# A change to a kernel

A Trainium2 kernel in Tile. Each change is traced through the code before it is run; then its result is given, and at the end why.

## The inputs

The reference program's inputs, by name, type and shape:

~~~text
x: float32 [3125, 256]
src: int32 [53125]
dst: int32 [53125]
edge_weight: float32 [53125]
L0_gnn_W0: float32 [128, 256]
L0_gnn_b0: float32 [128]
L0_gnn_W1: float32 [128, 128]
L0_gnn_b1: float32 [128]
L0_mix_wq: float32 [256, 256]
L0_mix_wk: float32 [256, 256]
L0_mix_wv: float32 [256, 256]
L0_mix_wo: float32 [256, 256]
L0_mix_bo: float32 [256]
L0_mix_ln_k_g: float32 [64]
L0_mix_ln_k_b: float32 [64]
L0_mix_ln_v_g: float32 [64]
L0_mix_ln_v_b: float32 [64]
L0_ffn_gate_w: float32 [256, 8]
L0_ffn_gate_b: float32 [8]
L0_ffn_w1: float32 [8, 256, 1024]
L0_ffn_b1: float32 [8, 1024]
L0_ffn_w2: float32 [8, 1024, 256]
L0_ffn_b2: float32 [8, 256]
~~~

## The kernel

This version passes the check below.

~~~python
from contextlib import ExitStack
import concourse.bass as bass
import concourse.tile as tile
from concourse import mybir
from concourse.masks import make_identity
from concourse._compat import with_exitstack
FP = mybir.dt.float32
BF = mybir.dt.bfloat16
I32 = mybir.dt.int32
AF = mybir.ActivationFunctionType
ALU = mybir.AluOpType
AX = mybir.AxisListType
PSUM = bass.MemoryType.PSUM
P = 128
N = 3125
D = 256
HD = 128
NE = 53125
NT = 25
NP = NT * P
LAST = N - (NT - 1) * P
SW = 512
STRIPS = [(0, 4), (4, 4), (8, 4), (12, 4), (16, 4), (20, 3), (23, 2)]
EL = 125
EK = NE // EL
EW = 5
NWIN = EK // EW
DUMP = NP * NP
GR = 5
NG = N // GR
GC = 125
NC = NG // GC
SLOT = 128
CA = NP // P
GP = GR * CA
GB = 16
NEXP = 8
CAP = 489
CT = [(j * P, min(P, CAP - j * P)) for j in range((CAP + P - 1) // P)]
F = 1024
FC = F // P
XROWS = NEXP * CAP
FAR = 1 << 20
XW = 2 * D + 2
EPS = 1e-5
FMAX = 3.4028234663852886e38
def rows_all(ap, offset, n):
    return bass.AP(tensor=ap.tensor, offset=ap.offset + offset, ap=[[0, P], [1, n]])
@with_exitstack
def gps_layer(ctx: ExitStack, tc: tile.TileContext, a: dict, out: bass.AP):
    nc = tc.nc
    both = nc.dram_tensor("adj", [2, NP * NP + EW * P, 1], FP, kind="Internal").ap()
    adj = both[0]
    keys = nc.dram_tensor("keys", [NE], FP, kind="Internal").ap()
    xbuf = nc.dram_tensor("xbuf", [XROWS, XW], FP, kind="Internal").ap()
    adj_rows = adj[0 : NP * NP].rearrange("(c r) one -> c (r one)", r=NP)
    const = ctx.enter_context(tc.tile_pool(name="const", bufs=1))
    keep = ctx.enter_context(tc.tile_pool(name="keep", bufs=1))
    small = ctx.enter_context(tc.tile_pool(name="small", bufs=3))
    ps_acc = ctx.enter_context(tc.tile_pool(name="ps_acc", bufs=2, space=PSUM))
    ps_mm = ctx.enter_context(tc.tile_pool(name="ps_mm", bufs=2, space=PSUM))
    def acc(side):
        return ps_acc.tile([P, SW], FP, tag=f"acc{side % 2}", name=f"acc{side % 2}")
    mm_pools = [ps_mm]
    def mm():
        mm_pools.append(mm_pools.pop(0))
        return mm_pools[-1].tile([P, SW], FP, tag="mm", name="mm")
    ident = const.tile([P, P], FP)
    make_identity(nc, ident)
    eps_t = const.tile([P, 1], FP)
    nc.vector.memset(eps_t, EPS)
    xa = keep.tile([P, NT, D], FP, tag="xa", name="xa")
    xn = keep.tile([P, NT, D], FP, tag="xn", name="xn")
    def load_tiles(dst, src, t0, t1):
        full = min(t1, NT - 1)
        if full > t0:
            nc.scalar.dma_start(
                dst[:, t0:full, :], src[t0 * P : full * P, :].rearrange("(t p) d -> p t d", p=P)
            )
        if t1 == NT:
            nc.scalar.dma_start(dst[:LAST, NT - 1, :], src[(NT - 1) * P : N, :])
    def inv_sqrt(dst, var, nt):
        v = small.tile([P, 4], FP, tag="nv", name="nv")[:, :nt]
        h = small.tile([P, 4], I32, tag="nh", name="nh")[:, :nt]
        t = small.tile([P, 4], FP, tag="nt", name="nt")[:, :nt]
        nc.vector.tensor_scalar(v, var, EPS, None, op0=ALU.add)
        nc.vector.tensor_scalar(h, v.bitcast(I32), 1, None, op0=ALU.arith_shift_right)
        nc.vector.tensor_scalar(
            dst.bitcast(I32), h, -1.0, float(0x5F3759DF), op0=ALU.mult, op1=ALU.add
        )
        for _ in range(3):
            nc.vector.scalar_tensor_tensor(t, dst, -0.5, dst, op0=ALU.mult, op1=ALU.mult)
            nc.vector.tensor_tensor(t, t, v, ALU.mult)
            nc.vector.scalar_tensor_tensor(dst, t, 1.5, dst, op0=ALU.add, op1=ALU.mult)
    def layer_norm(dst, src, nt):
        mv = small.tile([P, 4, 2], FP, tag="mv", name="mv")
        for j in range(nt):
            st = small.tile([P, 6], FP, tag="st", name="st")
            nc.vector.bn_stats(st, src[:, j, :])
            nc.vector.bn_aggr(mv[:, j, :], st)
        rs = small.tile([P, 4], FP, tag="rs", name="rs")
        nc.scalar.activation(rs[:, :nt], mv[:, :nt, 1], AF.Sqrt, bias=eps_t, scale=1.0)
        nc.vector.reciprocal(rs[:, :nt], rs[:, :nt])
        for j in range(nt):
            nc.vector.tensor_scalar(
                dst[:, j, :], src[:, j, :], mv[:, j, 0:1], rs[:, j : j + 1],
                op0=ALU.subtract, op1=ALU.mult,
            )
    def transposed(dst, src, nt):
        for d in range(2):
            pt = mm()
            for j in range(nt):
                nc.tensor.transpose(
                    pt[:, j * P : (j + 1) * P], src[:, j, d * P : (d + 1) * P], ident
                )
            nc.scalar.copy(dst[:, d, : nt * P], pt[:, : nt * P])
    def softmax(dst, src, nt, w):
        mx = small.tile([P, 4], FP, tag="mx", name="mx")
        nc.vector.tensor_reduce(mx[:, :nt], src, AX.X, ALU.max)
        nc.vector.tensor_tensor(
            dst, src, mx[:, :nt, None].to_broadcast([P, nt, w]), ALU.subtract
        )
        nc.scalar.activation(dst, dst, AF.Exp)
        sm = small.tile([P, 4], FP, tag="sm", name="sm")
        nc.vector.tensor_reduce(sm[:, :nt], dst, AX.X, ALU.add)
        nc.vector.reciprocal(sm[:, :nt], sm[:, :nt])
        nc.vector.tensor_tensor(
            dst, dst, sm[:, :nt, None].to_broadcast([P, nt, w]), ALU.mult
        )
    def general():
        with ExitStack() as ph:
            build = ph.enter_context(tc.tile_pool(name="g_build", bufs=1))
            wide = ph.enter_context(tc.tile_pool(name="g_wide", bufs=4))
            junk = ph.enter_context(tc.tile_pool(name="g_junk", bufs=2))
            win = ph.enter_context(tc.tile_pool(name="g_win", bufs=4))
            zero = build.tile([P, NP], FP)
            nc.vector.memset(zero, 0.0)
            def key_of(dst, t_src, t_dst):
                ri = build.tile([EL, EK], I32, tag="ri", name="ri")
                ci = build.tile([EL, EK], I32, tag="ci", name="ci")
                nc.sync.dma_start(ri, t_src)
                nc.sync.dma_start(ci, t_dst)
                rf = build.tile([EL, EK], FP, tag="rf", name="rf")
                cf = build.tile([EL, EK], FP, tag="cf", name="cf")
                nc.vector.tensor_copy(rf, ri)
                nc.vector.tensor_copy(cf, ci)
                nc.vector.scalar_tensor_tensor(
                    dst, cf, float(NP), rf, op0=ALU.mult, op1=ALU.add
                )
            key_f = build.tile([EL, EK], FP)
            key_of(key_f, a["src"], a["dst"])
            nc.sync.dma_start(keys.rearrange("(p k) -> p k", k=EK), key_f)
            key_c = build.tile([EL, EK], FP)
            key_of(key_c, a["src_c"], a["dst_c"])
            di = build.tile([EL, EK], I32)
            nc.gpsimd.iota(
                di.rearrange("p (w j) -> p w j", j=EW), pattern=[[0, NWIN], [EL, EW]],
                base=DUMP, channel_multiplier=1,
            )
            to_dump = build.tile([EL, EK], FP)
            nc.vector.tensor_copy(to_dump, di)
            nc.vector.tensor_sub(to_dump, to_dump, key_c)
            ei = build.tile([EL, EW * EL], I32)
            nc.gpsimd.iota(ei, pattern=[[1, EW * EL]], base=0, channel_multiplier=-1)
            later = build.tile([EL, EW * EL], BF)
            nc.vector.tensor_scalar(later, ei, 0.0, None, op0=ALU.is_gt)
            sums = build.tile([EL, EK], FP)
            idx = build.tile([EL, EK], I32)
            for t in range(NT):
                nc.gpsimd.dma_start(adj_rows[t * P : (t + 1) * P, :], zero)
            nc.gpsimd.dma_start(
                adj[NP * NP :].rearrange("(p f) one -> p (f one)", p=P), zero[:, :EW]
            )
            def window(w):
                kb = wide.tile([P, EW * EL], FP, tag="kb", name="kb")
                vb = wide.tile([P, EW * EL], FP, tag="vb", name="vb")
                nc.sync.dma_start(kb, rows_all(keys, w * EW * EL, EW * EL))
                nc.sync.dma_start(vb, rows_all(a["edge_weight"], w * EW * EL, EW * EL))
                seen = win.tile([EL, EW], FP, tag="seen", name="seen")
                for j in range(EW):
                    k = w * EW + j
                    key = key_c[:, k : k + 1]
                    n = (j + 1) * EL
                    jk = junk.tile([EL, EW * EL], FP, tag="jk", name="jk")
                    nc.vector.scalar_tensor_tensor(
                        jk[:, :n], kb[:EL, :n], key, vb[:EL, :n], op0=ALU.is_equal, op1=ALU.mult,
                        accum_out=sums[:, k : k + 1],
                    )
                    n = (EW - j) * EL
                    jb = junk.tile([EL, EW * EL], BF, tag="jb", name="jb")
                    nc.vector.scalar_tensor_tensor(
                        jb[:, :n], kb[:EL, j * EL :], key, later[:, :n], op0=ALU.is_equal,
                        op1=ALU.mult, accum_out=seen[:, j : j + 1],
                    )
                cols = slice(w * EW, (w + 1) * EW)
                nc.vector.scalar_tensor_tensor(
                    seen, seen, 0.0, to_dump[:, cols], op0=ALU.is_gt, op1=ALU.mult
                )
                nc.vector.tensor_add(idx[:, cols], seen, key_c[:, cols])
                for k in range(w * EW, (w + 1) * EW):
                    sc = nc.gpsimd.indirect_dma_start(
                        out=adj,
                        out_offset=bass.IndirectOffsetOnAxis(ap=idx[:, k : k + 1], axis=0),
                        in_=sums[:, k : k + 1],
                        in_offset=None,
                        compute_op=ALU.add,
                    )
                    if k > w * EW:
                        tc.declare_no_dep(
                            sc.ins, group=f"window{w}", reason="cells of a window are distinct"
                        )
                    tc.add_to_no_dep_group(f"window{w}", sc.ins)
            for w in range(NWIN):
                window(w)
    att_scope = ctx.enter_context(ExitStack())
    xt_pool = att_scope.enter_context(tc.tile_pool(name="xt_pool", bufs=1, side="right"))
    xnT = xt_pool.tile([P, 2, NP], FP)
    CH = 5
    def load_part(pool, s, q):
        t0, nt = STRIPS[s]
        c0, w = t0 * P, min(nt * P, N - t0 * P)
        at = pool.tile([P, CH, SW], FP, tag="at", name="at")
        r0, full = q * CH * P, min(CH, (N - q * CH * P) // P)
        nc.sync.dma_start(
            at[:, :full, :w],
            adj_rows[r0 : r0 + full * P, c0 : c0 + w].rearrange("(c p) r -> p c r", p=P),
        )
        if full < CH:
            nc.sync.dma_start(at[:LAST, full, :w], adj_rows[r0 + full * P : N, c0 : c0 + w])
        return at
    def multiply(ps, stationary, s, c, a_rows):
        t0, nt = STRIPS[s]
        w = min(nt * P, N - t0 * P)
        k = P if c < NT - 1 else LAST
        for d in range(len(ps)):
            nc.tensor.matmul(
                ps[d][:, :w], stationary(c, d)[:k], a_rows[:k, :w],
                start=(c == 0), stop=(c == NT - 1),
            )
    def xn_block(c, d):
        return xn[:, c, d * P : (d + 1) * P]
    with ExitStack() as ph:
        build = ph.enter_context(tc.tile_pool(name="build", bufs=1))
        early = ExitStack()
        find = early.enter_context(tc.tile_pool(name="find", bufs=1))
        prep = early.enter_context(tc.tile_pool(name="prep", bufs=NC))
        tab_i = find.tile([EL, EK + 1], I32)
        tab = find.tile([EL, EK + 2], FP)
        nc.sync.dma_start(tab_i[:, :EK], a["dst"])
        nc.sync.dma_start(tab_i[: EL - 1, EK : EK + 1], a["dst"][1:, 0:1])
        nc.vector.memset(tab[:, EK : EK + 1], 1e9)
        nc.vector.memset(xa[:, NT - 1, :], 0.0)
        load_tiles(xa, a["x"], 0, 4)
        load_tiles(xa, a["x"], 4, NT)
        fi = find.tile([P, 1], I32)
        nc.gpsimd.iota(fi, pattern=[[0, 1]], base=0, channel_multiplier=EK)
        ti = find.tile([P, NG], I32)
        nc.gpsimd.iota(ti, pattern=[[GR, NG]], base=0, channel_multiplier=0)
        gi = find.tile([P, NC], I32)
        nc.gpsimd.iota(gi, pattern=[[GR * GC, NC]], base=0, channel_multiplier=GR)
        si = find.tile([P, P], I32)
        nc.gpsimd.iota(si, pattern=[[1, P]], base=0, channel_multiplier=0)
        thr = find.tile([P, NG], FP)
        nc.vector.tensor_copy(thr, ti)
        g_thr = build.tile([P, NC], FP)
        nc.vector.tensor_copy(g_thr, gi)
        steps_f = build.tile([P, P], FP)
        nc.vector.tensor_copy(steps_f, si)
        ones_f = find.tile([P, EK], FP)
        nc.vector.memset(ones_f, 1.0)
        nc.vector.tensor_copy(tab[:, :EK], tab_i[:, :EK])
        nc.vector.tensor_copy(tab[: EL - 1, EK : EK + 1], tab_i[: EL - 1, EK : EK + 1])
        nc.vector.tensor_copy(tab[:, EK + 1 :], fi[:EL])
        part = find.tile([EL, NG], FP)
        nc.vector.tensor_scalar(part, thr[:EL], tab[:, EK : EK + 1], None, op0=ALU.is_le)
        nc.vector.scalar_tensor_tensor(
            part, thr[:EL], tab[:, 0:1], part, op0=ALU.is_gt, op1=ALU.mult
        )
        start = find.tile([GC, NC], FP)
        lt = find.tile([GC, EK], FP)
        first = find.tile([GC, NC], FP)
        for c in range(NC):
            p = mm()
            nc.tensor.matmul(
                p[:GC, : EK + 2], part[:, c * GC : (c + 1) * GC], tab, start=True, stop=True
            )
            nc.vector.scalar_tensor_tensor(
                lt, p[:GC, :EK], g_thr[:GC, c : c + 1], ones_f[:GC], op0=ALU.is_lt,
                op1=ALU.mult, accum_out=start[:, c : c + 1],
            )
            nc.vector.tensor_copy(first[:, c : c + 1], p[:GC, EK + 1 : EK + 2])
        some = find.tile([GC, NC], FP)
        nc.vector.tensor_scalar(some, g_thr[:GC], 0.0, None, op0=ALU.is_gt)
        nc.vector.tensor_tensor(start, start, some, ALU.mult)
        nc.vector.tensor_add(start, start, first)
        nc.vector.tensor_scalar(
            start, start, float(NE - SLOT), 0.0, op0=ALU.min, op1=ALU.max
        )
        start_i = find.tile([GC, NC], I32)
        nc.vector.tensor_copy(start_i, start)
        sources, targets = (
            a[x].rearrange("p (k one) -> (p k) one", one=1) for x in ("src", "dst")
        )
        weights = a["edge_weight"].rearrange("(e one) -> e one", one=1)
        edge = build.tile([P, 4, NG], FP)
        matched = find.tile([GC, NC], FP)
        runs = []
        for c in range(NC):
            q = prep.tile([GC, 4, SLOT], FP, tag="q", name="q")
            ends = prep.tile([GC, 2, SLOT], I32, tag="ends", name="ends")
            for dst, of in (
                (ends[:, 0, :], sources), (ends[:, 1, :], targets), (q[:, 3, :], weights)
            ):
                nc.gpsimd.indirect_dma_start(
                    out=dst,
                    out_offset=None,
                    in_=of,
                    in_offset=bass.IndirectOffsetOnAxis(ap=start_i[:, c : c + 1], axis=0),
                )
            runs.append((q, ends))
        for s in range(len(STRIPS)):
            t0, nt = STRIPS[s]
            c0, w = t0 * P, nt * P
            layer_norm(xn[:, t0 : t0 + nt, :], xa[:, t0 : t0 + nt, :], nt)
            transposed(xnT[:, :, c0 : c0 + w], xn[:, t0 : t0 + nt, :], nt)
        for c, (q, ends) in enumerate(runs):
            cut = prep.tile([GC, 2, SLOT], I32, tag="cut", name="cut")
            nc.vector.tensor_scalar(
                cut[:, 0, :], ends[:, 0, :], 7, None, op0=ALU.arith_shift_right
            )
            nc.vector.tensor_scalar(
                cut[:, 1, :], ends[:, 0, :], 127, None, op0=ALU.bitwise_and
            )
            nc.vector.tensor_tensor(
                q[:, 0, :], ends[:, 1, :], g_thr[:GC, c : c + 1].to_broadcast([GC, SLOT]),
                ALU.subtract,
            )
            nc.vector.tensor_copy(q[:, 1:3, :], cut)
            hit = prep.tile([GC, SLOT], FP, tag="hit", name="hit")
            nc.vector.tensor_scalar(hit, q[:, 0, :], float(GR) - 0.5, None, op0=ALU.is_lt)
            nc.vector.scalar_tensor_tensor(
                hit, q[:, 0, :], -0.5, hit, op0=ALU.is_gt, op1=ALU.mult,
                accum_out=matched[:, c : c + 1],
            )
            pt = mm()
            for i in range(4):
                nc.tensor.transpose(
                    pt[:, i * GC : (i + 1) * GC], q[:, i, :], ident[:GC, :GC]
                )
            nc.scalar.copy(
                edge[:, :, c * GC : (c + 1) * GC],
                pt[:, : 4 * GC].rearrange("p (i g) -> p i g", g=GC),
            )
        total = mm()
        nc.tensor.matmul(total[:1, :NC], ones_f[:GC, 0:1], matched, start=True, stop=True)
        found = find.tile([1, 1], FP)
        nc.vector.tensor_reduce(found, total[:1, :NC], AX.X, ALU.add)
        found_i = keep.tile([1, 1], I32, tag="found", name="found")
        nc.vector.tensor_copy(found_i, found)
        early.close()
        side_i = keep.tile([1, 1], I32, tag="side", name="side")
        nc.vector.tensor_scalar(side_i, found, float(NE), None, op0=ALU.is_lt)
        found_v = nc.values_load(found_i[0:1, 0:1], min_val=0, max_val=NE)
        with tc.If(found_v < NE):
            general()
        side = nc.sync.value_load(side_i[0:1, 0:1], min_val=0, max_val=1)
        ps_b = ph.enter_context(tc.tile_pool(name="ps_b", bufs=2, space=PSUM))
        sel = ph.enter_context(tc.tile_pool(name="sel", bufs=3))
        stage = ph.enter_context(tc.tile_pool(name="stage", bufs=2))
        first_a = ph.enter_context(tc.tile_pool(name="first_a", bufs=2))
        ps_0 = [acc(0) for _ in range(2)]
        def batch(g0):
            ng = min(GB, NG - g0)
            row, blk, cell, val = (edge[:, i, g0 : g0 + ng, None] for i in range(4))
            in_row = sel.tile([P, GB, GR], FP, tag="in_row", name="in_row")[:, :ng]
            nc.vector.tensor_tensor(
                in_row, steps_f[:, None, :GR].to_broadcast([P, ng, GR]),
                row.to_broadcast([P, ng, GR]), ALU.is_equal,
            )
            nc.vector.tensor_tensor(in_row, in_row, val.to_broadcast([P, ng, GR]), ALU.mult)
            in_blk = sel.tile([P, GB, CA], FP, tag="in_blk", name="in_blk")[:, :ng]
            nc.vector.tensor_tensor(
                in_blk, steps_f[:, None, :CA].to_broadcast([P, ng, CA]),
                blk.to_broadcast([P, ng, CA]), ALU.is_equal,
            )
            lhs = sel.tile([P, GB, GR, CA], FP, tag="lhs", name="lhs")[:, :ng]
            nc.vector.tensor_tensor(
                lhs, in_row[:, :, :, None].to_broadcast([P, ng, GR, CA]),
                in_blk[:, :, None, :].to_broadcast([P, ng, GR, CA]), ALU.mult,
            )
            rhs = sel.tile([P, GB, P], FP, tag="rhs", name="rhs")[:, :ng]
            nc.vector.tensor_tensor(
                rhs, steps_f[:, None, :].to_broadcast([P, ng, P]),
                cell.to_broadcast([P, ng, P]), ALU.is_equal,
            )
            st = stage.tile([P, GB, P], FP, tag="st", name="st_rows")
            for j0 in range(0, ng, 4):
                nj = min(4, ng - j0)
                p = ps_b.tile([P, SW], FP, tag="b", name="b") if j0 % 8 else acc(1)
                for j in range(nj):
                    nc.tensor.matmul(
                        p[:GP, j * P : (j + 1) * P], lhs[:, j0 + j], rhs[:, j0 + j],
                        start=True, stop=True,
                    )
                nc.scalar.copy(
                    st[:GP, j0 : j0 + nj, :],
                    p[:GP, : nj * P].rearrange("p (g b) -> p g b", b=P),
                )
            rows = both[bass.ds(side, 1), g0 * GP * P : (g0 + ng) * GP * P, :].rearrange(
                "two (g p b) one -> p g (two b one)", p=GP, b=P
            )
            nc.sync.dma_start(rows[:112], st[:112, :ng, :])
            nc.sync.dma_start(rows[112:GP], st[112:GP, :ng, :])
        ready = []
        done = 0
        per = CH * P // GR // GB
        for w in range(0, NG, GB):
            batch(w)
            b = w // GB
            if b % per == 1 and b > per:
                q = b // per - 1
                at = load_part(first_a, 0, q)
                ready += [(q * CH + i, at[:, i, :]) for i in range(CH)]
            if ready and b % 2:
                c, rows = ready.pop(0)
                multiply(ps_0, xn_block, 0, c, rows)
        at = load_part(first_a, 0, NT // CH - 1)
        ready += [(NT - CH + i, at[:, i, :]) for i in range(CH)]
        for c, rows in ready:
            multiply(ps_0, xn_block, 0, c, rows)
    w0T = const.tile([P, 2, HD], FP)
    nc.sync.dma_start(w0T, a["w0T"].rearrange("(c p) n -> p c n", p=P))
    w1T = const.tile([P, HD], FP)
    nc.sync.dma_start(w1T, a["w1T"])
    b0 = const.tile([P, 1], FP)
    nc.sync.dma_start(b0, a["b0"].rearrange("(p one) -> p one", one=1))
    b1 = const.tile([P, HD], FP)
    nc.sync.dma_start(b1, rows_all(a["b1"], 0, HD))
    gate_w = const.tile([P, 2, NEXP], FP)
    nc.sync.dma_start(gate_w, a["gate_w"].rearrange("(c p) n -> p c n", p=P))
    gate_b = const.tile([P, NEXP], FP)
    nc.sync.dma_start(gate_b, rows_all(a["gate_b"], 0, NEXP))
    f_b1 = const.tile([P, NEXP, FC], FP)
    nc.sync.dma_start(f_b1, a["f_b1"].rearrange("p (e f) -> p e f", f=FC))
    ones = const.tile([P, P], FP)
    nc.vector.memset(ones, 1.0)
    gate_c = const.tile([P, 2, NEXP], FP)
    pm = mm()
    for d in range(2):
        nc.tensor.matmul(pm[:, :NEXP], ones, gate_w[:, d, :], start=(d == 0), stop=(d == 1))
    nc.vector.scalar_tensor_tensor(
        gate_c, pm[:, None, :NEXP].to_broadcast([P, 2, NEXP]), -1.0 / D, gate_w,
        op0=ALU.mult, op1=ALU.add,
    )
    ri = const.tile([P, P], I32)
    nc.gpsimd.iota(ri, pattern=[[1, P]], base=0, channel_multiplier=-1)
    upto = const.tile([P, P], FP)
    nc.vector.tensor_scalar(upto, ri, 0.0, None, op0=ALU.is_ge)
    pi = const.tile([P, NEXP], I32)
    nc.gpsimd.iota(pi, pattern=[[-1, NEXP]], base=NEXP, channel_multiplier=0)
    rev = const.tile([P, NEXP], FP)
    nc.vector.tensor_copy(rev, pi)
    qi = const.tile([1, NEXP], I32)
    nc.gpsimd.iota(qi, pattern=[[CAP, NEXP]], base=-1, channel_multiplier=0)
    run = const.tile([P, NEXP], FP)
    nc.vector.memset(run, 0.0)
    nc.vector.tensor_copy(run[:1, :], qi)
    tok = const.tile([P, NT], I32)
    nc.gpsimd.iota(tok, pattern=[[P, NT]], base=0, channel_multiplier=1)
    s_idx = const.tile([P, NT], I32)
    gnn = ctx.enter_context(ExitStack())
    hold = gnn.enter_context(tc.tile_pool(name="hold", bufs=1))
    apool = gnn.enter_context(tc.tile_pool(name="apool", bufs=4))
    zpool = gnn.enter_context(tc.tile_pool(name="zpool", bufs=2))
    g_pool = att_scope.enter_context(tc.tile_pool(name="g_pool", bufs=1, side="right"))
    g = g_pool.tile([P, NT, HD], FP)
    att = att_scope.enter_context(tc.tile_pool(name="att", bufs=1, side="right"))
    w_kv = att.tile([P, 2, 2 * D], FP)
    w_q = att.tile([P, 2, D], FP)
    w_o = att.tile([P, 2, D], FP)
    ln_g = att.tile([P, 8, 64], FP)
    ln_b = att.tile([P, 8, 64], FP)
    b_o = att.tile([P, D], FP)
    kvT = att.tile([P, 2, P], FP)
    kvo = att.tile([P, 2, D], FP)
    w_mix = att.tile([P, 2, D], FP)
    nc.scalar.dma_start(w_kv, a["wkv"].rearrange("(c p) n -> p c n", p=P))
    nc.scalar.dma_start(w_q, a["wq"].rearrange("(c p) n -> p c n", p=P))
    nc.scalar.dma_start(w_o, a["woT"].rearrange("(c p) n -> p c n", p=P))
    nc.scalar.dma_start(b_o, rows_all(a["bo"], 0, D))
    for i, (gain, bias) in enumerate((("ln_k_g", "ln_k_b"), ("ln_v_g", "ln_v_b"))):
        for dst, name in ((ln_g, gain), (ln_b, bias)):
            v = a[name]
            nc.scalar.dma_start(
                dst[:, 4 * i : 4 * i + 4, :],
                bass.AP(tensor=v.tensor, offset=v.offset, ap=[[0, P], [0, 4], [1, 64]]),
            )
    nc.vector.memset(kvT, 0.0)
    kvp = att_scope.enter_context(tc.tile_pool(name="kvp", bufs=2, side="right"))
    hT = hold.tile([P, 2, NP], FP)
    nc.vector.memset(hT[:, :, N:], 0.0)
    empty = hold.tile([P, XW], FP)
    nc.vector.memset(empty, 0.0)
    nc.vector.memset(empty[:, 2 * D + 1 : 2 * D + 2].bitcast(I32), NP)
    n = NEXP * CAP // P
    nc.gpsimd.dma_start(
        xbuf[: n * P, :].rearrange("(p t) d -> p t d", p=P),
        empty[:, None, :].to_broadcast([P, n, XW]),
    )
    nc.gpsimd.dma_start(xbuf[n * P :, :], empty[: NEXP * CAP - n * P, :])
    def spmm(s, stationary, n, between=lambda i: None):
        ps = [acc(s) for _ in range(n)]
        for q in range(NT // CH):
            at = load_part(apool, s, q)
            for i in range(CH):
                multiply(ps, stationary, s, q * CH + i, at[:, i, :])
            between(s * (NT // CH) + q)
        return ps
    ps_kv = att_scope.enter_context(tc.tile_pool(name="ps_kv", bufs=1, space=PSUM))
    pk = [ps_kv.tile([P, P], FP, tag=f"kv{hp}", name=f"pk{hp}") for hp in range(2)]
    def kv_tile(t):
        pkv = mm()
        for d in range(2):
            nc.tensor.matmul(
                pkv, xnT[:, d, t * P : (t + 1) * P], w_kv[:, d, :],
                start=(d == 0), stop=(d == 1),
            )
        p3 = pkv.rearrange("p (h d) -> p h d", d=64)
        mean = small.tile([P, 8], FP, tag="kmean", name="kmean")
        nc.vector.tensor_reduce(mean, p3, AX.X, ALU.add)
        nc.vector.tensor_scalar_mul(mean, mean, 1.0 / 64.0)
        kv = kvp.tile([P, 8, 64], FP, tag="kv", name="kv")
        nc.vector.tensor_tensor(
            kv, p3, mean[:, :, None].to_broadcast([P, 8, 64]), ALU.subtract
        )
        sq = kvp.tile([P, 8, 64], FP, tag="sq", name="sq")
        nc.scalar.activation(sq, kv, AF.Square, scale=0.125)
        rs = small.tile([P, 8], FP, tag="krs", name="krs")
        nc.vector.tensor_reduce(rs, sq, AX.X, ALU.add)
        nc.scalar.activation(rs, rs, AF.Sqrt, bias=eps_t, scale=1.0)
        nc.vector.reciprocal(rs, rs)
        nc.vector.tensor_tensor(kv, kv, rs[:, :, None].to_broadcast([P, 8, 64]), ALU.mult)
        nc.vector.tensor_tensor(kv, kv, ln_g, ALU.mult)
        nc.vector.tensor_tensor(kv, kv, ln_b, ALU.add)
        n = P if t < NT - 1 else LAST
        for hp in range(2):
            nc.tensor.matmul(
                pk[hp], kv[:n, 4 + 2 * hp : 6 + 2 * hp, :], kv[:n, 2 * hp : 2 * hp + 2, :],
                start=(t == 0), stop=(t == NT - 1),
            )
    def mix_weights():
        for hp in range(2):
            for s in range(2):
                r = slice(64 * s, 64 * s + 64)
                nc.vector.tensor_scalar_mul(kvT[r, hp, r], pk[hp][r, r], 1.0 / N)
        for hp in range(2):
            p = mm()
            nc.tensor.matmul(p[:, :D], kvT[:, hp, :], w_o[:, hp, :], start=True, stop=True)
            nc.vector.tensor_copy(kvo[:, hp, :], p[:, :D])
        for i in range(2):
            p = mm()
            for hp in range(2):
                nc.tensor.matmul(
                    p[:, :D], w_q[:, hp, i * P : (i + 1) * P], kvo[:, hp, :],
                    start=(hp == 0), stop=(hp == 1),
                )
            nc.vector.tensor_copy(w_mix[:, i, :], p[:, :D])
    def mix_tiles(t0, nt):
        p = mm()
        for j in range(nt):
            for d in range(2):
                nc.tensor.matmul(
                    p[:, j * D : (j + 1) * D],
                    xnT[:, d, (t0 + j) * P : (t0 + j + 1) * P], w_mix[:, d, :],
                    start=(d == 0), stop=(d == 1),
                )
        x = xa[:, t0 : t0 + nt, :]
        nc.vector.tensor_tensor(
            x, x, p[:, : nt * D].rearrange("p (t d) -> p t d", d=D), ALU.add
        )
        nc.vector.tensor_tensor(x, x, b_o[:, None, :].to_broadcast([P, nt, D]), ALU.add)
    steps = []
    for t in range(NT):
        steps.append(lambda t=t: kv_tile(t))
    steps += [mix_weights] + [None] * 2
    steps += [lambda t=t: mix_tiles(t, min(2, NT - t)) for t in range(0, NT, 2)]
    def beside(i):
        if i < len(steps) and steps[i]:
            steps[i]()
    for s, (t0, nt) in enumerate(STRIPS):
        c0, w = t0 * P, min(nt * P, N - t0 * P)
        ps = spmm(s, xn_block, 2, lambda i: beside(i - NT // CH)) if s else ps_0
        nc.vector.tensor_copy(hT[:, 0, c0 : c0 + w], ps[0][:, :w])
        nc.scalar.copy(hT[:, 1, c0 : c0 + w], ps[1][:, :w])
        pg = mm()
        for j in range(nt):
            for d in range(2):
                nc.tensor.matmul(
                    pg[:, j * HD : (j + 1) * HD],
                    hT[:, d, c0 + j * P : c0 + (j + 1) * P], w0T[:, d, :],
                    start=(d == 0), stop=(d == 1),
                )
        nc.vector.tensor_copy(
            g[:, t0 : t0 + nt, :], pg[:, : nt * HD].rearrange("p (t d) -> p t d", d=HD)
        )
    late = keep.tile([P, NT, D], FP, tag="xn", name="late")
    s0, h_hi = late[:, :, :HD], late[:, :, HD:]
    def padded(p, t0, nt, func, **how):
        w = min(nt * P, N - t0 * P)
        zT = zpool.tile([P, SW], FP, tag="zT", name="zT")
        if w < nt * P:
            nc.vector.memset(zT[:, w : nt * P], 0.0)
        nc.scalar.activation(zT[:, :w], p[:, :w], func, **how)
        return zT
    for s, (t0, nt) in enumerate(STRIPS):
        (p,) = spmm(s, lambda c, d: g[:, c, :], 1, lambda i: beside(i + (len(STRIPS) - 1) * NT // CH))
        zT = padded(p, t0, nt, AF.Identity, bias=b0, scale=1.0)
        pz = mm()
        for j in range(nt):
            nc.tensor.transpose(
                pz[:, j * P : (j + 1) * P], zT[:, j * P : (j + 1) * P], ident
            )
        softmax(
            s0[:, t0 : t0 + nt, :], pz[:, : nt * P].rearrange("p (t d) -> p t d", d=HD), nt, HD
        )
        lo = zpool.tile([P, 4, HD], FP, tag="lo", name="lo")
        for j in range(0, nt, 2):
            m = min(2, nt - j)
            t = t0 + j
            pt = mm()
            for i in range(m):
                for d in range(2):
                    nc.tensor.transpose(
                        pt[:, i * D + d * P : i * D + (d + 1) * P],
                        hT[:, d, (t + i) * P : (t + i + 1) * P], ident,
                    )
            h3 = pt[:, : m * D].rearrange("p (t d) -> p t d", d=D)
            nc.scalar.copy(h_hi[:, t : t + m, :], h3[:, :, HD:])
            nc.vector.tensor_tensor(
                lo[:, j : j + m, :], h3[:, :, :HD], s0[:, t : t + m, :], ALU.add
            )
        nc.scalar.activation(lo[:, :nt, :], lo[:, :nt, :], AF.Tanh)
        x = xa[:, t0 : t0 + nt, :HD]
        nc.vector.tensor_tensor(x, x, lo[:, :nt, :], ALU.add)
    att_scope.close()
    mm_pools.append(ctx.enter_context(tc.tile_pool(name="ps_m2", bufs=2, space=PSUM)))
    wts = ctx.enter_context(tc.tile_pool(name="wts", bufs=2, side="right"))
    def expert_weights(e):
        w1 = wts.tile([P, 2, F], FP, tag="w1", name="w1")
        nc.scalar.dma_start(w1, a["f_w1"][e].rearrange("(c p) f -> p c f", p=P))
        w2 = wts.tile([P, FC, D], FP, tag="w2", name="w2")
        nc.scalar.dma_start(w2, a["f_w2"][e].rearrange("(c p) d -> p c d", p=P))
        b2 = wts.tile([P, D], FP, tag="b2", name="b2")
        nc.scalar.dma_start(b2, rows_all(a["f_b2"], e * D, D))
        return w1, w2, b2
    ahead = [expert_weights(e) for e in range(2)]
    strip = gnn.enter_context(tc.tile_pool(name="strip", bufs=2))
    rpool = gnn.enter_context(tc.tile_pool(name="rpool", bufs=3))
    for s, (t0, nt) in enumerate(STRIPS):
        tiles = slice(t0, t0 + nt)
        def st(tag):
            return small.tile([P, 4, NEXP], FP, tag=tag, name=tag)[:, :nt, :]
        def st1(tag):
            return small.tile([P, 4], FP, tag=tag, name=tag)[:, :nt]
        def wide_(v):
            return v[:, :, None].to_broadcast([P, nt, NEXP])
        rows = rpool.tile([P, 4, XW], FP, tag="rows", name="rows")[:, :nt, :]
        x = rows[:, :, D : 2 * D]
        nc.scalar.copy(x[:, :, :HD], xa[:, tiles, :HD])
        nc.gpsimd.tensor_copy(rows[:, :, 2 * D + 1].bitcast(I32), tok[:, tiles])
        stats = small.tile([P, 4, 2, 6], FP, tag="stats", name="stats")
        for j in range(nt):
            nc.vector.bn_stats(stats[:, j, 0, :], x[:, j, :HD])
        (p,) = spmm(s, lambda c, d: s0[:, c, :], 1)
        zT = padded(p, t0, nt, AF.Copy)
        pz = mm()
        for j in range(nt):
            nc.tensor.matmul(
                pz[:, j * HD : (j + 1) * HD], zT[:, j * P : (j + 1) * P], w1T,
                start=True, stop=True,
            )
        s1 = strip.tile([P, 4, HD], FP, tag="s1", name="s1")[:, :nt, :]
        nc.vector.tensor_tensor(
            s1, pz[:, : nt * HD].rearrange("p (t d) -> p t d", d=HD),
            b1[:, None, :].to_broadcast([P, nt, HD]), ALU.add,
        )
        mx = st1("mx1")
        nc.vector.tensor_reduce(mx, s1, AX.X, ALU.max, negate=True)
        sm = st1("sm1")
        for j in range(nt):
            nc.scalar.activation(
                s1[:, j, :], s1[:, j, :], AF.Exp, bias=mx[:, j : j + 1], scale=1.0,
                accum_out=sm[:, j : j + 1],
            )
        nc.vector.reciprocal(sm, sm)
        for j in range(nt):
            nc.vector.scalar_tensor_tensor(
                s1[:, j, :], s1[:, j, :], sm[:, j : j + 1], h_hi[:, t0 + j, :],
                op0=ALU.mult, op1=ALU.add,
            )
        nc.scalar.activation(s1, s1, AF.Tanh)
        nc.vector.tensor_tensor(x[:, :, HD:], xa[:, tiles, HD:], s1, ALU.add)
        xT = strip.tile([P, 2, SW], FP, tag="xT", name="xT")
        transposed(xT, x, nt)
        pg = mm()
        for j in range(nt):
            for d in range(2):
                nc.tensor.matmul(
                    pg[:, j * NEXP : (j + 1) * NEXP], xT[:, d, j * P : (j + 1) * P],
                    gate_c[:, d, :], start=(d == 0), stop=(d == 1),
                )
        mv = small.tile([P, 4, 2], FP, tag="mv", name="mv")[:, :nt, :]
        for j in range(nt):
            nc.vector.bn_stats(stats[:, j, 1, :], x[:, j, HD:])
            nc.vector.bn_aggr(mv[:, j, :], stats[:, j, :, :])
        rs = st1("rs2")
        inv_sqrt(rs, mv[:, :, 1], nt)
        logit = st("logit")
        nc.vector.tensor_tensor(
            logit, pg[:, : nt * NEXP].rearrange("p (t e) -> p t e", e=NEXP), wide_(rs), ALU.mult
        )
        nc.vector.tensor_tensor(
            logit, logit, gate_b[:, None, :].to_broadcast([P, nt, NEXP]), ALU.add
        )
        top = st1("top")
        nc.vector.tensor_reduce(top, logit, AX.X, ALU.max)
        oh = st("oh")
        nc.vector.tensor_tensor(oh, logit, wide_(top), ALU.is_ge)
        nc.vector.tensor_tensor(oh, oh, rev[:, None, :].to_broadcast([P, nt, NEXP]), ALU.mult)
        first = st1("first")
        nc.vector.tensor_reduce(first, oh, AX.X, ALU.max)
        nc.vector.tensor_tensor(oh, oh, wide_(first), ALU.is_equal)
        pp = mm()[:, : nt * NEXP]
        p3 = pp.rearrange("p (t e) -> p t e", e=NEXP)
        nc.tensor.matmul(
            pp, ones, run[:, None, :].to_broadcast([P, nt, NEXP]), start=True, stop=False
        )
        for j in range(nt - 1):
            nc.tensor.matmul(
                p3[:, j + 1 :, :], ones,
                oh[:, j : j + 1, :].to_broadcast([P, nt - 1 - j, NEXP]), start=False, stop=False,
            )
        nc.tensor.matmul(pp, upto, oh, start=False, stop=True)
        nmr = st1("nmr")
        nc.vector.scalar_tensor_tensor(
            nmr, mv[:, :, 0], -1.0, rs, op0=ALU.mult, op1=ALU.mult
        )
        for j in range(nt):
            nc.scalar.activation(
                rows[:, j, :D], x[:, j, :], AF.Identity, bias=nmr[:, j : j + 1],
                scale=rs[:, j : j + 1],
            )
        nc.vector.tensor_tensor(logit, logit, wide_(top), ALU.subtract)
        nc.scalar.activation(logit, logit, AF.Exp)
        end = st1("end")
        nc.vector.tensor_scalar(
            end, first, -float(CAP), float((NEXP + 1) * CAP), op0=ALU.mult, op1=ALU.add
        )
        took = st("took")
        nc.vector.tensor_tensor(took, oh, p3, ALU.mult)
        row = st1("row")
        nc.vector.tensor_reduce(row, took, AX.X, ALU.add)
        nc.vector.tensor_tensor(end, row, end, ALU.is_ge)
        nc.vector.scalar_tensor_tensor(
            s_idx[:, tiles], end, float(FAR), row, op0=ALU.mult, op1=ALU.add
        )
        sm = st1("sm2")
        nc.vector.tensor_reduce(sm, logit, AX.X, ALU.add)
        nc.vector.reciprocal(rows[:, :, 2 * D], sm)
        for j in range(nt):
            nc.vector.tensor_tensor(run, run, oh[:, j, :], ALU.add)
        for j in range(nt):
            t = t0 + j
            n = P if t < NT - 1 else LAST
            sc = nc.gpsimd.indirect_dma_start(
                out=xbuf,
                out_offset=bass.IndirectOffsetOnAxis(ap=s_idx[:n, t : t + 1], axis=0),
                in_=rows[:n, j, :],
                in_offset=None,
                bounds_check=XROWS - 1,
                oob_is_err=False,
            )
            tc.declare_no_dep(sc.ins, group="slots", reason="tokens have rows of their own")
            tc.add_to_no_dep_group("slots", sc.ins)
        full = min(nt, NT - 1 - t0)
        nc.sync.dma_start(
            out[t0 * P : (t0 + full) * P, :].rearrange("(t p) d -> p t d", p=P), x[:, :full, :]
        )
        if full < nt:
            nc.sync.dma_start(out[(t0 + full) * P : N, :], x[:LAST, full, :])
    gnn.close()
    with ExitStack() as ph:
        ffn = ph.enter_context(tc.tile_pool(name="ffn", bufs=2))
        fin = ph.enter_context(tc.tile_pool(name="fin", bufs=3))
        fc1 = ph.enter_context(tc.tile_pool(name="fc1", bufs=1))
        lim = fc1.tile([P, 3], FP)
        nc.vector.memset(lim[:, 0:1], 1e4)
        nc.vector.memset(lim[:, 1:2], -1e4)
        nc.vector.memset(lim[:, 2:3], 0.0)
        for e in range(NEXP):
            w1, w2, b2 = ahead[e] if e < 2 else expert_weights(e)
            r0, r1 = e * CAP, (e + 1) * CAP
            rw = r0 + CT[-1][0]
            xe = ffn.tile([P, 4, XW], FP, tag="xe", name="xe")
            nc.sync.dma_start(xe[:, :3, :], xbuf[r0:rw, :].rearrange("(t p) d -> p t d", p=P))
            nc.sync.dma_start(xe[: CT[-1][1], 3, :], xbuf[rw:r1, :])
            xeT = ffn.tile([P, 2, CAP], FP, tag="xeT", name="xeT")
            for d in range(2):
                pt = mm()
                for j, (c0, n) in enumerate(CT):
                    nc.tensor.transpose(
                        pt[:, c0 : c0 + n], xe[:n, j, d * P : (d + 1) * P], ident[:n, :n]
                    )
                nc.scalar.copy(xeT[:, d, :], pt[:, :CAP])
            hm = ffn.tile([P, FC, CAP], FP, tag="hm", name="hm")
            for f in range(FC):
                p = acc(f)
                for d in range(2):
                    nc.tensor.matmul(
                        p[:, :CAP], w1[:, d, f * P : (f + 1) * P], xeT[:, d, :],
                        start=(d == 0), stop=(d == 1),
                    )
                nc.scalar.activation(
                    hm[:, f, :], p[:, :CAP], AF.Relu, bias=f_b1[:, e, f : f + 1], scale=1.0
                )
            for j, (c0, n) in enumerate(CT):
                p = mm()
                for f in range(FC):
                    nc.tensor.matmul(
                        p[:n, :D], hm[:, f, c0 : c0 + n], w2[:, f, :],
                        start=(f == 0), stop=(f == FC - 1),
                    )
                y = fin.tile([P, D], FP, tag="y", name="y")[:n]
                nc.vector.tensor_tensor(y, p[:n, :D], b2[:n], ALU.add)
                nc.scalar.activation(y, y, AF.Copy, scale=xe[:n, j, 2 * D : 2 * D + 1])
                for i in range(3):
                    mk = fin.tile([P, D], I32, tag="mk", name="mk")[:n]
                    if i == 0:
                        nc.vector.tensor_scalar(mk, y, FMAX, None, op0=ALU.is_gt)
                    elif i == 1:
                        nc.vector.tensor_scalar(mk, y, -FMAX, None, op0=ALU.is_lt)
                    else:
                        nc.vector.tensor_tensor(mk, y, y, ALU.not_equal)
                    nc.vector.copy_predicated(y, mk, lim[:n, i : i + 1].to_broadcast([n, D]))
                nc.vector.tensor_tensor(y, y, xe[:n, j, D : 2 * D], ALU.add)
                sc = nc.gpsimd.indirect_dma_start(
                    out=out,
                    out_offset=bass.IndirectOffsetOnAxis(
                        ap=xe[:n, j, 2 * D + 1 : 2 * D + 2].bitcast(I32), axis=0
                    ),
                    in_=y,
                    in_offset=None,
                    bounds_check=N - 1,
                    oob_is_err=False,
                )
                tc.declare_no_dep(sc.ins, group="out", reason="tokens have rows of their own")
                tc.add_to_no_dep_group("out", sc.ins)
def kernel(**inputs):
    import numpy as np
    import concourse.bacc as bacc
    from concourse.bass_utils import run_bass_kernel_spmd
    v = {k: np.asarray(x) for k, x in inputs.items()}
    by_column = lambda x: x.reshape(EK, EL).T
    laid = {
        "x": v["x"],
        "src": v["src"].reshape(EL, EK),
        "dst": v["dst"].reshape(EL, EK),
        "src_c": by_column(v["src"]),
        "dst_c": by_column(v["dst"]),
        "edge_weight": v["edge_weight"],
        "w0T": v["L0_gnn_W0"].T,
        "b0": v["L0_gnn_b0"],
        "w1T": v["L0_gnn_W1"].T,
        "b1": v["L0_gnn_b1"],
        "wq": v["L0_mix_wq"],
        "wkv": np.concatenate([v["L0_mix_wk"].T, v["L0_mix_wv"].T], axis=1),
        "woT": v["L0_mix_wo"].T,
        "bo": v["L0_mix_bo"],
        "ln_k_g": v["L0_mix_ln_k_g"],
        "ln_k_b": v["L0_mix_ln_k_b"],
        "ln_v_g": v["L0_mix_ln_v_g"],
        "ln_v_b": v["L0_mix_ln_v_b"],
        "gate_w": v["L0_ffn_gate_w"],
        "gate_b": v["L0_ffn_gate_b"],
        "f_w1": v["L0_ffn_w1"],
        "f_b1": v["L0_ffn_b1"].reshape(NEXP, FC, P).transpose(2, 0, 1).reshape(P, NEXP * FC),
        "f_w2": v["L0_ffn_w2"],
        "f_b2": v["L0_ffn_b2"].reshape(NEXP * D),
    }
    nc = bacc.Bacc("TRN2", target_bir_lowering=False, num_devices=1)
    arrays, args = {}, {}
    for name, x in laid.items():
        x = np.ascontiguousarray(x)
        arrays[f"in_{name}"] = x
        args[name] = nc.dram_tensor(
            f"in_{name}", x.shape, mybir.dt.from_np(x.dtype), kind="ExternalInput"
        ).ap()
    out = nc.dram_tensor("out_0", (N, D), FP, kind="ExternalOutput").ap()
    with tile.TileContext(nc) as tc:
        gps_layer(tc, args, out)
    r = run_bass_kernel_spmd(nc, [arrays], core_ids=[0])
    return r.results[0]["out_0"]
~~~

## The check

Each version is built for the chip and then run in the instruction-level simulator with its race detector on. The run must end, and the outputs must be finite and agree with the reference within bounds. A version can fail by a data race, a semaphore race, a deadlock, NaN or inf, wrong values, a read of memory that it has not written, or a refusal by the build. The simulator fills memory that was never written with NaN and refuses most reads of bytes that still belong to an earlier tile. Tile gives a tile its slot at its first write; tiles of one tag take their slots in the order in which the code first writes them, while other ready work may be reordered; a deadlock over slots is found when the kernel is built.

## Change 1, to the kernel above

~~~diff
--- before.py
+++ after.py
@@ -40,6 +40,7 @@
 F = 1024
 FC = F // P
 XROWS = NEXP * CAP
+FILL = 3
 FAR = 1 << 20
 XW = 2 * D + 2
 EPS = 1e-5
@@ -49,8 +50,7 @@
 @with_exitstack
 def gps_layer(ctx: ExitStack, tc: tile.TileContext, a: dict, out: bass.AP):
     nc = tc.nc
-    both = nc.dram_tensor("adj", [2, NP * NP + EW * P, 1], FP, kind="Internal").ap()
-    adj = both[0]
+    adj = nc.dram_tensor("adj", [NP * NP + EW * P, 1], FP, kind="Internal").ap()
     keys = nc.dram_tensor("keys", [NE], FP, kind="Internal").ap()
     xbuf = nc.dram_tensor("xbuf", [XROWS, XW], FP, kind="Internal").ap()
     adj_rows = adj[0 : NP * NP].rearrange("(c r) one -> c (r one)", r=NP)
@@ -358,12 +358,6 @@
         found_i = keep.tile([1, 1], I32, tag="found", name="found")
         nc.vector.tensor_copy(found_i, found)
         early.close()
-        side_i = keep.tile([1, 1], I32, tag="side", name="side")
-        nc.vector.tensor_scalar(side_i, found, float(NE), None, op0=ALU.is_lt)
-        found_v = nc.values_load(found_i[0:1, 0:1], min_val=0, max_val=NE)
-        with tc.If(found_v < NE):
-            general()
-        side = nc.sync.value_load(side_i[0:1, 0:1], min_val=0, max_val=1)
         ps_b = ph.enter_context(tc.tile_pool(name="ps_b", bufs=2, space=PSUM))
         sel = ph.enter_context(tc.tile_pool(name="sel", bufs=3))
         stage = ph.enter_context(tc.tile_pool(name="stage", bufs=2))
@@ -406,13 +400,12 @@
                     st[:GP, j0 : j0 + nj, :],
                     p[:GP, : nj * P].rearrange("p (g b) -> p g b", b=P),
                 )
-            rows = both[bass.ds(side, 1), g0 * GP * P : (g0 + ng) * GP * P, :].rearrange(
-                "two (g p b) one -> p g (two b one)", p=GP, b=P
+            rows = adj[g0 * GP * P : (g0 + ng) * GP * P, :].rearrange(
+                "(g p b) one -> p g (b one)", p=GP, b=P
             )
             nc.sync.dma_start(rows[:112], st[:112, :ng, :])
             nc.sync.dma_start(rows[112:GP], st[112:GP, :ng, :])
         ready = []
-        done = 0
         per = CH * P // GR // GB
         for w in range(0, NG, GB):
             batch(w)
@@ -428,6 +421,26 @@
         ready += [(NT - CH + i, at[:, i, :]) for i in range(CH)]
         for c, rows in ready:
             multiply(ps_0, xn_block, 0, c, rows)
+    gnn = ctx.enter_context(ExitStack())
+    hold = gnn.enter_context(tc.tile_pool(name="hold", bufs=1))
+    hT = hold.tile([P, 2, NP], FP)
+    nc.vector.memset(hT[:, :, N:], 0.0)
+    def to_hT(s, ps):
+        t0, nt = STRIPS[s]
+        c0, w = t0 * P, min(nt * P, N - t0 * P)
+        nc.vector.tensor_copy(hT[:, 0, c0 : c0 + w], ps[0][:, :w])
+        nc.scalar.copy(hT[:, 1, c0 : c0 + w], ps[1][:, :w])
+    to_hT(0, ps_0)
+    found_v = nc.values_load(found_i[0:1, 0:1], min_val=0, max_val=NE)
+    with tc.If(found_v < NE):
+        general()
+        with tc.tile_pool(name="again", bufs=2) as again:
+            ps_0 = [acc(0) for _ in range(2)]
+            for q in range(NT // CH):
+                at = load_part(again, 0, q)
+                for i in range(CH):
+                    multiply(ps_0, xn_block, 0, q * CH + i, at[:, i, :])
+            to_hT(0, ps_0)
     w0T = const.tile([P, 2, HD], FP)
     nc.sync.dma_start(w0T, a["w0T"].rearrange("(c p) n -> p c n", p=P))
     w1T = const.tile([P, HD], FP)
@@ -468,8 +481,6 @@
     tok = const.tile([P, NT], I32)
     nc.gpsimd.iota(tok, pattern=[[P, NT]], base=0, channel_multiplier=1)
     s_idx = const.tile([P, NT], I32)
-    gnn = ctx.enter_context(ExitStack())
-    hold = gnn.enter_context(tc.tile_pool(name="hold", bufs=1))
     apool = gnn.enter_context(tc.tile_pool(name="apool", bufs=4))
     zpool = gnn.enter_context(tc.tile_pool(name="zpool", bufs=2))
     g_pool = att_scope.enter_context(tc.tile_pool(name="g_pool", bufs=1, side="right"))
@@ -497,17 +508,6 @@
             )
     nc.vector.memset(kvT, 0.0)
     kvp = att_scope.enter_context(tc.tile_pool(name="kvp", bufs=2, side="right"))
-    hT = hold.tile([P, 2, NP], FP)
-    nc.vector.memset(hT[:, :, N:], 0.0)
-    empty = hold.tile([P, XW], FP)
-    nc.vector.memset(empty, 0.0)
-    nc.vector.memset(empty[:, 2 * D + 1 : 2 * D + 2].bitcast(I32), NP)
-    n = NEXP * CAP // P
-    nc.gpsimd.dma_start(
-        xbuf[: n * P, :].rearrange("(p t) d -> p t d", p=P),
-        empty[:, None, :].to_broadcast([P, n, XW]),
-    )
-    nc.gpsimd.dma_start(xbuf[n * P :, :], empty[: NEXP * CAP - n * P, :])
     def spmm(s, stationary, n, between=lambda i: None):
         ps = [acc(s) for _ in range(n)]
         for q in range(NT // CH):
@@ -589,9 +589,9 @@
             steps[i]()
     for s, (t0, nt) in enumerate(STRIPS):
         c0, w = t0 * P, min(nt * P, N - t0 * P)
-        ps = spmm(s, xn_block, 2, lambda i: beside(i - NT // CH)) if s else ps_0
-        nc.vector.tensor_copy(hT[:, 0, c0 : c0 + w], ps[0][:, :w])
-        nc.scalar.copy(hT[:, 1, c0 : c0 + w], ps[1][:, :w])
+        if s:
+            ps = spmm(s, xn_block, 2, lambda i: beside(i - NT // CH))
+            to_hT(s, ps)
         pg = mm()
         for j in range(nt):
             for d in range(2):
@@ -603,6 +603,18 @@
         nc.vector.tensor_copy(
             g[:, t0 : t0 + nt, :], pg[:, : nt * HD].rearrange("p (t d) -> p t d", d=HD)
         )
+        if s == FILL:
+            empty = hold.tile([P, XW], FP)
+            nc.vector.tensor_scalar(
+                empty, hT[:, 0, (FILL + 1) * SW - XW : (FILL + 1) * SW], 0.0, 0.0, op0=ALU.is_lt, op1=ALU.mult
+            )
+            nc.vector.memset(empty[:, 2 * D + 1 : 2 * D + 2].bitcast(I32), NP)
+            n = NEXP * CAP // P
+            nc.gpsimd.dma_start(
+                xbuf[: n * P, :].rearrange("(p t) d -> p t d", p=P),
+                empty[:, None, :].to_broadcast([P, n, XW]),
+            )
+            nc.gpsimd.dma_start(xbuf[n * P :, :], empty[: NEXP * CAP - n * P, :])
     late = keep.tile([P, NT, D], FP, tag="xn", name="late")
     s0, h_hi = late[:, :, :HD], late[:, :, HD:]
     def padded(p, t0, nt, func, **how):
~~~

### Trace

1. The hunks in order.
 - Constants: `FILL = 3` is added.
 - DRAM: `both` with two halves becomes one `adj` of `[NP * NP + EW * P, 1]`, that is 10,240,640 cells.
 - After `early.close()`: `side_i`, `found_v`, the `tc.If` and `side` go.
 - `batch`: `rows` is a static view of `adj`. `done` goes.
 - After the `ph` block: `gnn`, `hold`, `hT`, its pad memset, `to_hT`, then `values_load` and a `tc.If` with `general()`, pool `again` and a second strip 0 into tag `acc0`.
 - Later: the old `gnn`, `hold`, `hT` and `empty` lines go. The strip loop calls `to_hT` only for `s` above 0.
 - At `s == FILL`, `empty` is made from a slice of `hT` and `xbuf` is filled.

2. Names. `both` was used only in `adj = both[0]` and `batch`, both rewritten. `side` as a value was used only in `rows`; the remaining uses are the keyword `side="right"` and the parameter of `acc`. `done` was never read. `found` lives in `find`, which closes at `early.close()`, but the late load reads `found_i`, a `keep` tile written by `tensor_copy(found_i, found)` before that close. No name is left dangling.

3. The view `rows`. It starts at `g0 * GP * P`, with GP = 5 * 25 = 125.
 - For g0 = 0 and ng = 16 it spans 16 * 125 * 128 = 256,000 cells, which is 80 rows of 3200.
 - `"(g p b) one -> p g (b one)"` gives [125, 16, 128], cut into `[:112]` and `[112:125]`, matching `st[:112, :ng, :]` and the rest.
 - Middle batch: g0 = 320 starts at cell 5,120,000, row 1600.
 - Last batch: g0 = 624, ng = 1, ends at 625 * 16000 = 10,000,000 = 3125 * 3200.

 So every cell of rows 0 to 3124 is written whichever path is taken, since the writes no longer go to another half.

4. Does the first strip read rows before they are written? `per` = 5 * 128 / 5 / 16 = 8.
 - At b = 9, q = 0 reads rows 0 to 639, written by batches 0 to 7.
 - b = 17, 25 and 33 give q = 1, 2 and 3.
 - After the loop q = 4 reads rows 2560 to 3124, with `full` = 4 and a tail of LAST = 53 rows.

 The writes are traced before the loads on the same tensor, so Tile inserts the waits. The dynamic index is gone, so the overlap is now static. Closed.

5. General input: can the partial fast-path matrix poison anything? The gather starts are clamped to 0 and `NE - SLOT`, so edges are real data, and `edge` has 128 partitions from transposes of 128 columns. Its sums are finite, and strip 0 reads them into `ps_0` and `hT`. Later `general()` zeroes rows 0 to 3199 through `adj_rows[t * P : (t + 1) * P, :]` and the dump cells through `adj[NP * NP :]`, 640 of them. Then it adds every edge. Largest dump index: 10,240,000 + 4 * 125 + 124 = 10,240,624, inside the tensor. Stale fast-path cells do not survive.

6. Order of that zeroing. The zero DMAs go out on `nc.gpsimd`, while batch writes and strip 0 loads went out on `nc.sync`. The Trainium skill's DMA page says queues do not order dependent DMAs and only a full completion semaphore does. Here the WAW against `nc.sync.dma_start(rows[:112], ...)` and the WAR against `load_part(first_a, 0, q)` are both accesses of one `adj` tensor traced earlier, so Tile derives semaphore waits. The only exemptions are `declare_no_dep(... group=f"window{w}")`, which covers scatters of one window and not the zeroing. Inside the branch, `load_part(again, 0, q)` is RAW on zeros and scatters, tracked likewise. No unordered pair is found.

7. PSUM. Banks: `acc0` 2, `acc1` 2, `mm` 2, `ps_b` 2, eight in all, and `ps_b` closes with `ph`.
 - The first `ps_0` takes both `acc0` slots. `to_hT(0, ps_0)` is its last reader and precedes the If.
 - Inside the If, two new `acc(0)` tiles take those slots after the copies.
 - They are evacuated inside the If by the second `to_hT`. Strip 2 then takes `acc0` again.

 Could the If wait on something issued only after it? Its slots are freed by instructions before it. Within it, `again` has 2 buffers and five loads; load 2 needs load 0's five block multiplies, traced earlier. No cycle. Each accumulation starts at `c == 0` and stops at `c == 24`, so no group straddles the branch.

8. Python tracing of the If: the body always traces, and `ps_0` is rebound, but the strip loop no longer reads `ps_0`. `to_hT` takes its tile as an argument. When the branch is skipped at run time, `hT` strip 0 keeps the first copy; when taken, it is overwritten by vector and scalar, ordered WAW with the first copies.

9. Space at the branch, in KiB approximately: `keep` 50, `xnT` 25, `hold` 27, `g_build` about 33, `g_wide` 20, `g_junk` 7.5, plus small and const around 10. That is about 173 against 208. `again` (20) opens after general's pools close. `apool` and later pools see the same `hold` as before. Pools nest: general's and `again` close before `apool` opens. No shortage.

10. `hT` now sits where `build` stood. Does its memset overwrite live bytes? `ph` is closed before `hold` opens, and slots of a closed pool pass on only after its tiles are released by their accessors, so the memset waits. The pad columns 3125 to 3199 are written once; strip 6 writes 2944 to 3124 and leaves them. All 3200 columns have a writer before `pg` reads strip 6.

11. The strip loop. For s = 0, `pg` reads columns 0 to 511 of `hT`, written before or within the If. For s = 1, `spmm` yields `ps` and `to_hT(1, ps)`. `beside(i - NT // CH)` begins with i = 5, giving step 0, unchanged.

12. `empty`. The slice is 4 * 512 - 514 = 1534 to 2047, width 514 = XW. Strip 3 is tiles 12 to 15, columns 1536 to 2047; the two extra columns belong to strip 2. All are in half 0 and written by `to_hT`. `is_lt 0.0` gives 0 or 1, times 0.0 gives 0, so even odd values leave zero. Both operands are fp32 SBUF on VectorE at 4-byte starts, with two immediates. Column 513 is then set to the integer NP, WAW on the same engine and tracked. The Vector page warns that same-engine program order alone is not safe for a read after a write; Tile supplies the wait here.

13. Does the fill still come before its users? n = 3912 // 128 = 30, so 3840 rows plus 72. The fill is traced in the first strip pass, and token scatters `out=xbuf` in the third. The group `"slots"` holds only scatters, so each keeps its dependency on the fill. Rebinding `n` at function level touches no closure: `spmm`, `kv_tile` and `window` have their own `n`. `hold` closes at `gnn.close()`, after all of this.

14. Control values: `values_load(found_i...)` now comes after the batches, but `found_i` is a `keep` tile with its own tag and nothing overwrites it. The If now also holds matmuls and scalar copies. `values_load` names no engine, unlike the old `nc.sync.value_load`, and whether it serves all engines is not printed; nothing shown restricts it.

15. Weighing. No certain fault appears. The riskiest new access is the zeroing of `adj` after it was written by batches and read by strip 0; it closes on both being traced accesses of the single `adj` tensor with no exemption. Next is `hT` written in a conditional, which closes on the unconditional first `to_hT(0, ps_0)`. The residual risk lies in matmuls inside the If. The forecast is a pass.

Verdict before the run: it passes the check (chance of passing: 86 in 100).

### Result

The version passed the check. It also gave the right result on a Trainium2 chip.

## Why change 1 passed

A near version read memory that it had not written, or went out of bounds:

~~~text
RuntimeError: Attempt to read data for sbuf tensor hT_1996 (id: 295) accessed memory that's potentially conflicting with
  - edge_153 (line 305, id: 27)
~~~

From that version to this one:

~~~diff
--- before.py
+++ after.py
@@ -607,5 +607,5 @@
             empty = hold.tile([P, XW], FP)
             nc.vector.tensor_scalar(
-                empty, hT[:, 0, FILL * SW : FILL * SW + XW], 0.0, 0.0, op0=ALU.is_lt, op1=ALU.mult
+                empty, hT[:, 0, (FILL + 1) * SW - XW : (FILL + 1) * SW], 0.0, 0.0, op0=ALU.is_lt, op1=ALU.mult
             )
             nc.vector.memset(empty[:, 2 * D + 1 : 2 * D + 2].bitcast(I32), NP)
~~~

The easiest place to break was the read that makes `empty`. At `s == FILL`, with `FILL = 3`, only strips 0 to 3 have gone through `to_hT`, so half 0 of `hT` has been written in columns 0 to 2047 and in the pad from 3125. `XW` is 514 and a strip 512 wide. `(FILL + 1) * SW - XW : (FILL + 1) * SW` is 1534 to 2047: two columns of strip 2 and all of strip 3.

The near version read `FILL * SW : FILL * SW + XW`, 1536 to 2049. Columns 2048 and 2049 belong to strip 4, not yet written. The change opens `hold` after the `ph` block ends. The message names the pair, a read of `hT_1996` against `edge_153`, so those bytes still belonged to `edge`, from pool `build`.

The deciding rule comes from the check, and the message shows it: most reads of bytes that still belong to an earlier tile are refused, as the near version's was. The values would not have mattered for finite data, since the comparison is multiplied by 0.0; the near version on a chip is not run.

The reused `adj` holds because the zeroing in `general()` and the reload are ordinary traced accesses, outside the `window` groups. That the first `to_hT(0, ps_0)` stands outside the `tc.If` keeps strip 0 defined when the branch is skipped.

The trace in hindsight. The forecast was right. Step 12 decided it: it counted 1534 to 2047, assigned the first two columns to strip 2, and found a writer for all of them. Step 10 saw that `hT` may stand where `build` stood, which the near version's message bears out for `edge`. Step 15 ranked the `adj` zeroing first and left out the `empty` slice, which the near version shows to be the tight spot. Step 14 rested on how `values_load` serves the engines, which is not printed; the build and run settle that this If with matmuls is accepted. The space estimate of step 9 is settled likewise. No run shown says whether the test inputs take the branch, so steps 5 and 6 on its contents stay argued from the code.

To carry over. When an instruction reads a slice of a tile that a loop fills strip by strip, count both ends of the slice against the strips written by that iteration, above all where the slice is wider than a strip and the tile reuses a closed pool's space.
